# Tensor-engine issue code for the gate and up products: the start-up case moved into its own function, the matmul call shared, one helper renamed

A Trainium2 kernel in raw Bass, reviewed for correctness before it was run.

## The reference

~~~python
import numpy as np
import jax
import jax.numpy as jnp
def _softmax(x, axis=-1):
    return jax.nn.softmax(x, axis=axis)
def _gelu(x):
    return jax.nn.gelu(x, approximate=True)
def _silu(x):
    return jax.nn.silu(x)
def _sigmoid(x):
    return jax.nn.sigmoid(x)
def _layernorm(x, axis=-1, eps=1e-05):
    m = jnp.mean(x, axis=axis, keepdims=True)
    v = jnp.var(x, axis=axis, keepdims=True)
    return (x - m) / jnp.sqrt(v + eps)
def _scatter_add(tgt, idx, src, axis=0):
    return tgt.at[idx].add(src)
def _segment_sum(src, seg, n):
    return jax.ops.segment_sum(src, seg, n)
kernel_name = 'mk_cond_resid_d1_seqx_r4_d18104'
def setup_inputs(seed: int=0):
    np.random.seed(seed)
    _w = jnp.asarray
    def _rec_inputs():
        import jax
        import jax.numpy as jnp
        _rk = jax.random.key(seed)
        x = -0.0005207 + 1.001 * jax.random.normal(jax.random.fold_in(_rk, 1), (64, 64, 256), jnp.float32)
        _lenS = 64 - jax.random.randint(jax.random.fold_in(_rk, 7), (64,), 0, max(1, 64 // 4) + 1, jnp.int32)
        _lenS2 = 64 - jax.random.randint(jax.random.fold_in(_rk, 8), (64,), 0, max(1, 64 // 4) + 1, jnp.int32)
        fside_Bx8_0 = jax.random.uniform(jax.random.fold_in(_rk, 11), (64, 8), jnp.float32, 0.0, 0.556406)
        condB_sharedgateprob = jax.random.uniform(jax.random.fold_in(_rk, 12), (64,), jnp.float32, 0.0, 0.794948)
        return (x, fside_Bx8_0, condB_sharedgateprob)
    x, fside_Bx8_0, condB_sharedgateprob = _rec_inputs()
    def _L0_cond_setup():
        import jax, jax.numpy as jnp
        import numpy as np
        E, B, S, D, F = (8, 2, 256, 256, 1024)
        key = jax.random.key(seed)
        ks = jax.random.split(key, 9)
        sc_d = 1.0 / np.sqrt(D)
        sc_f = 1.0 / np.sqrt(F)
        hidden_states = jax.random.normal(ks[0], (B, S, D), dtype=jnp.float32)
        gating_probs = jax.nn.softmax(jax.random.normal(ks[1], (B, E), dtype=jnp.float32), axis=-1)
        shared_gate_prob = jax.nn.sigmoid(jax.random.normal(ks[2], (B, 1), dtype=jnp.float32))
        Wg = jax.random.normal(ks[3], (E, D, F), dtype=jnp.float32) * sc_d
        Wu = jax.random.normal(ks[4], (E, D, F), dtype=jnp.float32) * sc_d
        Wd = jax.random.normal(ks[5], (E, F, D), dtype=jnp.float32) * sc_f
        Sg = jax.random.normal(ks[6], (D, F), dtype=jnp.float32) * sc_d
        Su = jax.random.normal(ks[7], (D, F), dtype=jnp.float32) * sc_d
        Sd = jax.random.normal(ks[8], (F, D), dtype=jnp.float32) * sc_f
        return {'hidden_states': hidden_states, 'gating_probs': gating_probs, 'shared_gate_prob': shared_gate_prob, 'Wg': Wg, 'Wu': Wu, 'Wd': Wd, 'Sg': Sg, 'Su': Su, 'Sd': Sd}
    _L0_cond_all = _L0_cond_setup()
    _L0_cond_in = {k: v for k, v in _L0_cond_all.items() if k in ('Wg', 'Wu', 'Wd', 'Sg', 'Su', 'Sd')}
    del _L0_cond_all
    return {'x': x, 'fside_Bx8_0': fside_Bx8_0, 'condB_sharedgateprob': condB_sharedgateprob, 'L0_cond_Wg': _L0_cond_in['Wg'], 'L0_cond_Wu': _L0_cond_in['Wu'], 'L0_cond_Wd': _L0_cond_in['Wd'], 'L0_cond_Sg': _L0_cond_in['Sg'], 'L0_cond_Su': _L0_cond_in['Su'], 'L0_cond_Sd': _L0_cond_in['Sd']}
def reference(x, fside_Bx8_0, condB_sharedgateprob, L0_cond_Wg, L0_cond_Wu, L0_cond_Wd, L0_cond_Sg, L0_cond_Su, L0_cond_Sd):
    import jax
    import jax.numpy as jnp
    def _L0_cond_ref(hidden_states, gating_probs, shared_gate_prob, Wg, Wu, Wd, Sg, Su, Sd):
        import jax, jax.numpy as jnp
        import numpy as np
        E, B, S, D, F = (8, 2, 256, 256, 1024)
        h = hidden_states
        g = jnp.einsum('bsd,edf->ebsf', h, Wg)
        u = jnp.einsum('bsd,edf->ebsf', h, Wu)
        expert_outs = jnp.einsum('ebsf,efd->ebsd', jax.nn.silu(g) * u, Wd)
        expert_output = jnp.einsum('be,ebsd->bsd', gating_probs, expert_outs)
        shared = jnp.einsum('bsf,fd->bsd', jax.nn.silu(h @ Sg) * (h @ Su), Sd)
        sg = shared_gate_prob[:, :, None]
        return (1.0 - sg) * expert_output + sg * shared
    x = x + _L0_cond_ref(x, fside_Bx8_0, condB_sharedgateprob[:, None], L0_cond_Wg, L0_cond_Wu, L0_cond_Wd, L0_cond_Sg, L0_cond_Su, L0_cond_Sd)
    return x
_drawn_inputs = setup_inputs
def setup_inputs(seed=0):
    import zlib
    import numpy as np
    out = dict(_drawn_inputs(seed))
    spreads = {}
    factors = {}
    for name, (base, spread) in spreads.items():
        noise = np.random.default_rng([zlib.crc32(name.encode()), seed]).standard_normal(out[name].shape)
        drawn = base * np.exp(spread * noise) if base else spread * noise
        out[name] = jnp.asarray(drawn.astype(out[name].dtype))
    for name, factor in factors.items():
        out[name] = (out[name] * factor).astype(out[name].dtype)
    return out
~~~

## The kernel before

This version passed the check below.

~~~python
from contextlib import ExitStack
import concourse.bass as bass
from concourse import mybir
F32 = mybir.dt.float32
F32R = mybir.dt.float32r
ALU = mybir.AluOpType
ACT = mybir.ActivationFunctionType
P = 128
TB = 512
WARM = 7
def not_first(b):
    return not (isinstance(b, int) and b == 0)
def moe_program(nc, x_dram, gating_dram, shared_dram, w_dram, out_dram):
    NT, _, K, _ = x_dram.shape
    NE, NF, _, SLICE = w_dram.shape
    BATCH = shared_dram.shape[0]
    SEQ = NT * TB // BATCH
    BPB = TB // SEQ
    NB = NE * NT
    D = K * P
    with ExitStack() as ctx:
        def sb(name, shape, dt=F32):
            return ctx.enter_context(nc.sbuf_tensor(name, shape, dt))
        def sem(name):
            return ctx.enter_context(nc.semaphore(name))
        out_acc = sb("out_acc", [P, NT * K * TB])
        x_hi = sb("x_hi", [P, NT * K * TB], F32R)
        x_lo = sb("x_lo", [P, NT * K * TB], F32R)
        w_stage = sb("w_stage", [P, NF, SLICE])
        w_hi = sb("w_hi", [P, NF, SLICE], F32R)
        w_lo = sb("w_lo", [P, NF, SLICE], F32R)
        h = sb("h", [P, 2, TB])
        h_hi = sb("h_hi", [P, 2, TB], F32R)
        h_lo = sb("h_lo", [P, 2, TB], F32R)
        scaled = sb("scaled", [P, K * TB])
        zero = sb("zero", [P, 1])
        silu_of_zero = sb("silu_of_zero", [P, 1])
        warm = sb("warm", [P, TB], F32R)
        gates = sb("gates", [P, BATCH, NE - 1])
        coef = sb("coef", [P, NE * BATCH])
        one_minus = sb("one_minus", [P, BATCH])
        g_ps = ctx.enter_context(nc.psum_tensor("g_ps", [P, 2, TB], F32))
        u_ps = ctx.enter_context(nc.psum_tensor("u_ps", [P, 2, TB], F32))
        down_ps = ctx.enter_context(nc.psum_tensor("down_ps", [P, K, TB], F32))
        x0_landed = [sem(f"x0_landed{k}") for k in range(K)]
        w0_gate_landed = sem("w0_gate_landed")
        w0_rest_landed = sem("w0_rest_landed")
        x_landed = [sem(f"x_landed{t}") for t in range(1, NT)]
        w_landed = [sem(f"w_landed{s}") for s in range(NF)]
        gates_landed = sem("gates_landed")
        gates_step = sem("gates_step")
        coef_ready = sem("coef_ready")
        zero_set = sem("zero_set")
        warm_set = sem("warm_set")
        x0_hi_done = sem("x0_hi_done")
        x0_ready = sem("x0_ready")
        w0_gate_hi_done = sem("w0_gate_hi_done")
        w0_gate_ready = sem("w0_gate_ready")
        w0_rest_hi_done = sem("w0_rest_hi_done")
        x_hi_done = sem("x_hi_done")
        x_ready = sem("x_ready")
        w_hi_done = sem("w_hi_done")
        w_ready = sem("w_ready")
        g_done = sem("g_done")
        u_done = sem("u_done")
        silu_done = sem("silu_done")
        h_done = sem("h_done")
        h_hi_done = sem("h_hi_done")
        h_lo_done = sem("h_lo_done")
        down_done = sem("down_done")
        scaled_done = sem("scaled_done")
        acc_done = sem("acc_done")
        last_down = sem("last_down")
        last_scaled = sem("last_scaled")
        last_acc = sem("last_acc")
        stored = sem("stored")
        block = ctx.enter_context(nc.Block())
        XB = K * TB
        GATE = K * P
        @block.sync
        def _(sp):
            def load_x(t):
                sp.dma_start(out_acc[:, t * XB:(t + 1) * XB],
                             x_dram[t].rearrange("p k n -> p (k n)")).then_inc(x_landed[t - 1], 16)
            sp.dma_start(w_stage[:, 0, :GATE], w_dram[0, 0][:, :GATE]).then_inc(w0_gate_landed, 16)
            sp.dma_start(out_acc[:, TB:XB], x_dram[0][:, 1:].rearrange("p k n -> p (k n)")).then_inc(x0_landed[1], 16)
            for s in range(1, NF):
                sp.dma_start(w_stage[:, s, :], w_dram[0, s]).then_inc(w_landed[s], 16)
            sp.dma_start(gates[:].rearrange("p b e -> p (b e)"),
                         gating_dram.rearrange("b e -> (b e)").partition_broadcast(P)).then_inc(gates_landed, 16)
            sp.dma_start(coef[:, (NE - 1) * BATCH:], shared_dram.partition_broadcast(P)).then_inc(gates_landed, 16)
            for t in range(1, NT):
                load_x(t)
            with sp.Fori(1, NE) as e:
                for s in range(NF):
                    sp.wait_ge(w_ready, (e - 1) * NF + (s + 1))
                    sp.dma_start(w_stage[:, s, :],
                                 w_dram[bass.ds(e, 1), s].rearrange("a p n -> (a p) n")).then_inc(w_landed[s], 16)
            for t in range(NT - 1):
                sp.wait_ge(acc_done, NB - NT + t + 1)
                sp.dma_start(out_dram[t].rearrange("p k n -> p (k n)"),
                             out_acc[:, t * XB:(t + 1) * XB]).then_inc(stored, 16)
            for d in range(K):
                sp.wait_ge(last_acc, d + 1)
                c = (NT - 1) * XB + d * TB
                sp.dma_start(out_dram[NT - 1][:, d], out_acc[:, c:c + TB]).then_inc(stored, 16)
            sp.wait_ge(stored, 16 * (NT - 1 + K))
        @block.gpsimd
        def _(pool):
            def split_x(t):
                c = slice(t * XB, (t + 1) * XB)
                pool.wait_ge(x_landed[t - 1], 16)
                nc.gpsimd.tensor_copy(x_hi[:, c], out_acc[:, c]).then_inc(x_hi_done, 1)
                pool.wait_ge(x_hi_done, t)
                nc.gpsimd.tensor_tensor(x_lo[:, c], out_acc[:, c], x_hi[:, c].bitcast(F32),
                                        ALU.subtract).then_inc(x_ready, 1)
            def split_slice(s, done):
                nc.gpsimd.tensor_tensor(w_hi[:, s, :], w_stage[:, s, :], zero[:, 0:1].to_broadcast([P, SLICE]),
                                        ALU.subtract).then_inc(w_hi_done, 1)
                pool.wait_ge(w_hi_done, done + 1)
                nc.gpsimd.tensor_tensor(w_lo[:, s, :], w_stage[:, s, :], w_hi[:, s, :].bitcast(F32),
                                        ALU.subtract).then_inc(w_ready, 1)
            nc.gpsimd.memset(zero[:], 0.0).then_inc(zero_set, 1)
            for s in range(1, NF):
                pool.wait_ge(w_landed[s], 16)
                nc.gpsimd.tensor_copy(w_hi[:, s, :], w_stage[:, s, :]).then_inc(w_hi_done, 1)
            pool.wait_ge(x_ready, 1)
            for t in range(1, NT):
                split_x(t)
            pool.wait_ge(zero_set, 1)
            with pool.Fori(1, NE) as e:
                for s in range(NF):
                    pool.wait_ge(w_landed[s], e * 16 + (16 if s else 0))
                    pool.wait_ge(down_done, e * (NT * NF) + (s + 1 - NF))
                    split_slice(s, e * NF + (s - 1))
        @block.tensor
        def _(pe):
            def product(out, weight, hi, lo, first, last):
                nc.tensor.matmul(out, weight[0], hi, start=first, stop=False)
                nc.tensor.matmul(out, weight[0], lo, start=False, stop=False)
                return nc.tensor.matmul(out, weight[1], hi, start=False, stop=last)
            def tile(s, c):
                return w_hi[:, s, c * P:(c + 1) * P], w_lo[:, s, c * P:(c + 1) * P]
            def up(s, b, t):
                first = s == 0 and not not_first(b)
                if not first:
                    pe.wait_ge(w_ready, (b // NT) * NF + (s + 1))
                if s == 0 and not first:
                    pe.wait_ge(x_ready, t + 1)
                for ps, read, done, c0 in ((g_ps, silu_done, g_done, 0), (u_ps, h_done, u_done, K)):
                    if s >= 2 or not_first(b):
                        pe.wait_ge(read, b * NF + (s - 1))
                    if first:
                        pe.wait_ge(*((w0_gate_ready, 1) if c0 == 0 else (w_ready, 1)))
                    for k in range(K):
                        if first and c0 == 0:
                            pe.wait_ge(*((x0_ready, k + 1) if k < K - 1 else (x_ready, 1)))
                        col = t * XB + k * TB
                        last = product(ps[:, s % 2, :], tile(s, c0 + k), x_hi[:, bass.ds(col, TB)],
                                       x_lo[:, bass.ds(col, TB)], k == 0, k == K - 1)
                    last.then_inc(done, 1)
            def down(s, b, parts=False):
                pe.wait_ge(h_lo_done, b * NF + (s + 1))
                if s == 0 and not_first(b):
                    pe.wait_ge(scaled_done, b)
                for d in range(K):
                    last = product(down_ps[:, d, :], tile(s, 2 * K + d), h_hi[:, s % 2, :], h_lo[:, s % 2, :],
                                   s == 0, s == NF - 1)
                    if parts:
                        last.then_inc(last_down, 1)
                if not parts:
                    last.then_inc(down_done, 1)
            def rest(b, t):
                for s in range(1, NF):
                    up(s, b, t)
                    down(s - 1, b)
            def whole(b):
                rest(b, b % NT)
                up(0, b + 1, (b + 1) % NT)
                down(NF - 1, b)
            pe.wait_ge(warm_set, 1)
            for _ in range(WARM):
                nc.tensor.matmul(down_ps[:, 0, :], warm[:, :P], warm[:], start=True, stop=True)
            up(0, 0, 0)
            whole(0)
            with pe.Fori(1, NB - 1) as b:
                whole(b)
            rest(NB - 1, NT - 1)
            down(NF - 1, NB - 1, parts=True)
        @block.scalar
        def _(act):
            def step(s, b):
                early = s < 2 and not not_first(b)
                act.wait_ge(g_done, b * NF + (s + 1))
                if not early:
                    act.wait_ge(h_lo_done, b * NF + (s - 1))
                nc.scalar.activation(h[:, s % 2, :], g_ps[:, s % 2, :], ACT.Silu).then_inc(silu_done, 1)
                act.wait_ge(h_done, b * NF + (s + 1))
                if not early:
                    act.wait_ge(down_done, b * NF + (s - 1))
                nc.scalar.copy(h_hi[:, s % 2, :], h[:, s % 2, :]).then_inc(h_hi_done, 1)
            def rest(b):
                for s in range(1, NF):
                    step(s, b)
            act.dma_start(out_acc[:, :TB], x_dram[0][:, 0]).then_inc(x0_landed[0], 16)
            act.dma_start(w_stage[:, 0, GATE:], w_dram[0, 0][:, GATE:]).then_inc(w0_rest_landed, 16)
            act.wait_ge(warm_set, 1)
            nc.scalar.activation(silu_of_zero[:], warm[:, 0:1].bitcast(F32), ACT.Silu)
            for k in range(K):
                act.wait_ge(x0_landed[k], 16)
                nc.scalar.copy(x_hi[:, k * TB:(k + 1) * TB], out_acc[:, k * TB:(k + 1) * TB]).then_inc(x0_hi_done, 1)
            act.wait_ge(w0_rest_landed, 16)
            nc.scalar.copy(w_hi[:, 0, GATE:], w_stage[:, 0, GATE:]).then_inc(w0_rest_hi_done, 1)
            step(0, 0)
            rest(0)
            with act.Fori(1, NB) as b:
                step(0, b)
                rest(b)
        @block.vector
        def _(dve):
            def step(s, b):
                dve.wait_ge(u_done, b * NF + (s + 1))
                dve.wait_ge(silu_done, b * NF + (s + 1))
                nc.vector.tensor_tensor(h[:, s % 2, :], u_ps[:, s % 2, :], h[:, s % 2, :],
                                        ALU.mult).then_inc(h_done, 1)
                dve.wait_ge(h_hi_done, b * NF + (s + 1))
                nc.vector.tensor_tensor(h_lo[:, s % 2, :], h[:, s % 2, :], h_hi[:, s % 2, :].bitcast(F32),
                                        ALU.subtract).then_inc(h_lo_done, 1)
            def finish(b, t):
                dve.wait_ge(down_done, b * NF + NF)
                c = coef[:, bass.ds(b * BPB, BPB)]
                c = bass.AP(c.tensor, c.offset, [c.ap[0], [0, K], c.ap[1], [0, SEQ]])
                split = "p (k b n) -> p k b n"
                nc.vector.tensor_tensor(scaled[:].rearrange(split, k=K, b=BPB),
                                        down_ps[:].rearrange("p k (b n) -> p k b n", b=BPB), c,
                                        ALU.mult).then_inc(scaled_done, 1)
                acc = out_acc[:, bass.ds(t * XB, XB)]
                dve.wait_ge(scaled_done, b + 1)
                nc.vector.tensor_tensor(acc, acc, scaled[:], ALU.add).then_inc(acc_done, 1)
            def lo(dst, whole, hi, done):
                nc.vector.tensor_tensor(dst, whole, hi.bitcast(F32), ALU.subtract).then_inc(done, 1)
            def slice_lo(s):
                dve.wait_ge(w_hi_done, s)
                lo(w_lo[:, s, :], w_stage[:, s, :], w_hi[:, s, :], w_ready)
            def coefficients():
                dve.wait_ge(gates_landed, 32)
                shared = coef[:, (NE - 1) * BATCH:]
                nc.vector.tensor_scalar(one_minus[:], shared, -1.0, 1.0, ALU.mult, ALU.add).then_inc(gates_step, 1)
                dve.wait_ge(gates_step, 1)
                for e in range(NE - 1):
                    last = nc.vector.tensor_tensor(coef[:, e * BATCH:(e + 1) * BATCH], gates[:, :, e], one_minus[:],
                                                   ALU.mult)
                last.then_inc(coef_ready, 1)
            nc.vector.memset(warm[:].bitcast(F32), 0.0).then_inc(warm_set, 1)
            dve.wait_ge(w0_gate_landed, 16)
            nc.vector.tensor_copy(w_hi[:, 0, :GATE], w_stage[:, 0, :GATE]).then_inc(w0_gate_hi_done, 1)
            dve.wait_ge(w0_gate_hi_done, 1)
            lo(w_lo[:, 0, :GATE], w_stage[:, 0, :GATE], w_hi[:, 0, :GATE], w0_gate_ready)
            for k in range(K):
                dve.wait_ge(x0_hi_done, k + 1)
                c = slice(k * TB, (k + 1) * TB)
                lo(x_lo[:, c], out_acc[:, c], x_hi[:, c], x0_ready if k < K - 1 else x_ready)
            dve.wait_ge(w0_rest_hi_done, 1)
            lo(w_lo[:, 0, GATE:], w_stage[:, 0, GATE:], w_hi[:, 0, GATE:], w_ready)
            for s in range(NF):
                if s + 1 < NF:
                    slice_lo(s + 1)
                step(s, 0)
            coefficients()
            step(0, 1)
            dve.wait_ge(coef_ready, 1)
            finish(0, 0)
            with dve.Fori(1, NB - 1) as b:
                for s in range(1, NF):
                    step(s, b)
                step(0, b + 1)
                finish(b, b % NT)
            for s in range(1, NF):
                step(s, NB - 1)
            for d in range(K):
                dve.wait_ge(last_down, d + 1)
                part = scaled[:, d * TB:(d + 1) * TB]
                c = coef[:, (NB - 1) * BPB:]
                c = bass.AP(c.tensor, c.offset, [c.ap[0], c.ap[1], [0, SEQ]])
                split = "p (b n) -> p b n"
                nc.vector.tensor_tensor(part.rearrange(split, b=BPB), down_ps[:, d, :].rearrange(split, b=BPB), c,
                                        ALU.mult).then_inc(last_scaled, 1)
                acc = out_acc[:, (NT - 1) * XB + d * TB:(NT - 1) * XB + (d + 1) * TB]
                dve.wait_ge(last_scaled, d + 1)
                nc.vector.tensor_tensor(acc, acc, part, ALU.add).then_inc(last_acc, 1)
def kernel(x, fside_Bx8_0, condB_sharedgateprob, L0_cond_Wg, L0_cond_Wu, L0_cond_Wd, L0_cond_Sg, L0_cond_Su,
           L0_cond_Sd):
    import numpy as np
    import concourse.bacc as bacc
    from concourse.bass_utils import run_bass_kernel_spmd
    x, gating, shared, wg, wu, wd, sg, su, sd = (np.asarray(a) for a in (
        x, fside_Bx8_0, condB_sharedgateprob, L0_cond_Wg, L0_cond_Wu, L0_cond_Wd, L0_cond_Sg, L0_cond_Su,
        L0_cond_Sd))
    D, F = sg.shape
    K, NF, NE = D // P, F // P, wg.shape[0] + 1
    NT = x.size // D // TB
    xt = np.ascontiguousarray(x.reshape(NT, TB, K, P).transpose(0, 3, 2, 1))
    def columns(w, s):
        w = np.concatenate([w, s[None]]).reshape(NE, K, P, NF, P)
        return w.transpose(0, 3, 2, 1, 4)
    down = np.concatenate([wd, sd[None]]).reshape(NE, NF, P, K, P)
    w = np.concatenate([columns(wg, sg), columns(wu, su), down], axis=3)
    w = np.ascontiguousarray(w.reshape(NE, NF, P, 3 * K * P))
    nc = bacc.Bacc("TRN2", target_bir_lowering=False, num_devices=1)
    arrays = {"x_t": xt, "gating": np.ascontiguousarray(gating), "shared": np.ascontiguousarray(shared), "w": w}
    aps = [nc.dram_tensor(n, a.shape, F32, kind="ExternalInput").ap() for n, a in arrays.items()]
    out = nc.dram_tensor("out", xt.shape, F32, kind="ExternalOutput").ap()
    moe_program(nc, *aps, out)
    r = run_bass_kernel_spmd(nc, [arrays], core_ids=[0])
    got = r.results[0]["out"]
    return got.transpose(0, 3, 2, 1).reshape(x.shape)
~~~

## The change

The rewrite separates the very first gate/up product from the steady-state `up`. `up` then carries only the ordinary waits, and `first_up` spells out the staggered start: gate weights, x chunk by chunk, then the remaining weights. The operand slicing for one contraction chunk moves into `up_product`, which both functions share, and `whole` becomes `block_of`. The instruction stream on the tensor queue is meant to stay as it was.

~~~diff
--- before.py
+++ after.py
@@ -140,26 +140,34 @@
                 nc.tensor.matmul(out, weight[0], lo, start=False, stop=False)
                 return nc.tensor.matmul(out, weight[1], hi, start=False, stop=last)
             def tile(s, c):
                 return w_hi[:, s, c * P:(c + 1) * P], w_lo[:, s, c * P:(c + 1) * P]
+            def up_product(ps, s, c0, k, t):
+                x = bass.ds(t * XB + k * TB, TB)
+                return product(ps[:, s % 2, :], tile(s, c0 + k), x_hi[:, x], x_lo[:, x], k == 0, k == K - 1)
             def up(s, b, t):
-                first = s == 0 and not not_first(b)
-                if not first:
-                    pe.wait_ge(w_ready, (b // NT) * NF + (s + 1))
-                if s == 0 and not first:
+                pe.wait_ge(w_ready, (b // NT) * NF + (s + 1))
+                if s == 0:
                     pe.wait_ge(x_ready, t + 1)
                 for ps, read, done, c0 in ((g_ps, silu_done, g_done, 0), (u_ps, h_done, u_done, K)):
                     if s >= 2 or not_first(b):
                         pe.wait_ge(read, b * NF + (s - 1))
-                    if first:
-                        pe.wait_ge(*((w0_gate_ready, 1) if c0 == 0 else (w_ready, 1)))
                     for k in range(K):
-                        if first and c0 == 0:
-                            pe.wait_ge(*((x0_ready, k + 1) if k < K - 1 else (x_ready, 1)))
-                        col = t * XB + k * TB
-                        last = product(ps[:, s % 2, :], tile(s, c0 + k), x_hi[:, bass.ds(col, TB)],
-                                       x_lo[:, bass.ds(col, TB)], k == 0, k == K - 1)
+                        last = up_product(ps, s, c0, k, t)
                     last.then_inc(done, 1)
+            def first_up():
+                pe.wait_ge(w0_gate_ready, 1)
+                for k in range(K):
+                    if k < K - 1:
+                        pe.wait_ge(x0_ready, k + 1)
+                    else:
+                        pe.wait_ge(x_ready, 1)
+                    last = up_product(g_ps, 0, 0, k, 0)
+                last.then_inc(g_done, 1)
+                pe.wait_ge(w_ready, 1)
+                for k in range(K):
+                    last = up_product(u_ps, 0, K, k, 0)
+                last.then_inc(u_done, 1)
             def down(s, b, parts=False):
                 pe.wait_ge(h_lo_done, b * NF + (s + 1))
                 if s == 0 and not_first(b):
                     pe.wait_ge(scaled_done, b)
@@ -173,19 +181,19 @@
             def rest(b, t):
                 for s in range(1, NF):
                     up(s, b, t)
                     down(s - 1, b)
-            def whole(b):
+            def block_of(b):
                 rest(b, b % NT)
                 up(0, b + 1, (b + 1) % NT)
                 down(NF - 1, b)
             pe.wait_ge(warm_set, 1)
             for _ in range(WARM):
                 nc.tensor.matmul(down_ps[:, 0, :], warm[:, :P], warm[:], start=True, stop=True)
-            up(0, 0, 0)
-            whole(0)
+            first_up()
+            block_of(0)
             with pe.Fori(1, NB - 1) as b:
-                whole(b)
+                block_of(b)
             rest(NB - 1, NT - 1)
             down(NF - 1, NB - 1, parts=True)
         @block.scalar
         def _(act):
~~~

## The check

The check is the build for the chip, then a run in the instruction-level simulator with its race detector on. The run must end, and the outputs must be finite and agree with the reference within bounds. The ways it can end:

A. it passes
B. a data race: two accesses to the same memory (SBUF, PSUM or DRAM) that nothing orders, a PSUM bank conflict among them
C. a semaphore race: a wait that different increments can meet, or an increment or clear that is not ordered with a wait and can change what the wait sees
D. deadlock or hang: instructions wait on each other for ever, whether the build finds the cycle, the simulator stops, or the run times out
E. NaN or inf turns up in an output or on the way
F. wrong values: finite, but they differ from the reference by more than the check allows
G. a read of memory that was never written or still holds another tile's data, or an access out of bounds
H. the build refuses the kernel: no space, an operand or instruction that the hardware rules do not allow, or a check of the builder such as low-precision accumulation
I. the chip stops the program with an error

## The review, before the run

Sizes: D=256 gives K=2. F=1024 gives NF=8. NE=9, NT=4096/512=8, NB=72, XB=1024, GATE=256. Only the `@block.tensor` body changes, so the question is whether the PE queue still holds the same waits, matmuls and increments in the same order.

**First product (least trusted place).** The old `up(0, 0, 0)` skipped both leading waits and the PSUM read wait. It then issued:
- `w0_gate_ready>=1`, `x0_ready>=1`, three matmuls
- `x_ready>=1`, three matmuls, `g_done+1`
- `w_ready>=1`, six matmuls, `u_done+1`

`first_up` emits exactly this. With K=2, k=0 takes `pe.wait_ge(x0_ready, k + 1)` and k=1 takes `pe.wait_ge(x_ready, 1)`. The gate call `up_product(g_ps, 0, 0, k, 0)` reads columns 0..255, the GATE part guarded by `w0_gate_ready`. The up call uses c0=K and reads columns 256..511. Those are guarded by `w_ready>=1`, which DVE raises after waiting on `w0_rest_hi_done`. ACT's `x_hi` writes reach PE through `x0_hi_done`, then DVE's `x0_ready` or `x_ready`.

**Other calls of `up`.** The waits on `w_ready` and, for s=0, `x_ready` are now unconditional. No remaining call has s=0 with b the integer 0. `rest(0, 0)` starts at s=1, and `block_of(0)` calls `up(0, 1, 1)`, where the old `first` was already false. So no wait is added or lost. `(b // NT) * NF + (s + 1)` is 9 for block 8, slice 0, and peaks at 72, the total supplied. `x_ready` reaches 8 and the largest wait is 8.

**Increment counts.** `g_done` and `u_done` each get 1 from `first_up`, 8 from each of blocks 0..70 and 7 from the last `rest`: 1+568+7=576=72·8. ACT and DVE wait up to 576. `down_done` gets 71·8+7=575, and its largest waiter is ACT at 71·8+6=574. The last `down` goes to `last_down`, once per d, as before.

**PSUM reuse.** `if s >= 2 or not_first(b)` still guards each refill. For slice s of block b the wait is b·8+s−1, meaning slice s−2, the previous user of buffer `s % 2`, has been read. For `up(0, b + 1, …)` it is (b+1)·8−1, which is slice 6 of block b and has the same parity. Slices 0 and 1 of block 0 use fresh buffers. `down_ps` keeps `scaled_done>=b`, and the warm-up matmuls precede it on the same queue.

**Accumulation.** `up_product` passes `k == 0` and `k == K - 1` unchanged, so each group starts once and stops once. `g_ps` and `u_ps` buffers are one 2 KiB bank each and `down_ps` has one bank per d, so no `start` clears another open group. That follows the Trainium skill's PSUM page, where a first matmul clears the written bits of its whole bank. Six banks are used in total.

**Dynamic slice.** `x = bass.ds(t * XB + k * TB, TB)` is built once and used for both `x_hi` and `x_lo`. The old code built two slices from one `col` expression, so the expression was already shared. The offset is evaluated inside the same loop body and nothing rewrites `b` between the two uses. For t=7, k=1 the slice ends at 7·1024+512+512=8192, the tensor width.

**Names.** The local `x` shadows nothing used in `moe_program`. `block_of` does not touch `block`, and the `whole` parameter of DVE's `lo` is separate. No call to the old `whole` remains. `XB`, `K` and `tile` are in scope.

**Untouched.** Weight reload still waits on `w_ready` for SP and `down_done` for Pool. The h buffers, gating coefficients, stores, dtypes and the hi/lo split are as in the version that passed. SBUF is about 190 KiB per partition.

Every suspicion ends in an identical instruction sequence. What is left is the small chance that a reused slice object behaves differently.

A 96%, B 1%, C 0.5%, D 0.5%, E 0.2%, F 0.6%, G 0.4%, H 0.7%, I 0.1%.

Forecast: A

## The result

The version passed the check.

## Why

The earlier version passed the check. The diff touches only the `@block.tensor` body and, worked out by hand, leaves the PE queue unchanged. With K=2, NF=8, NT=8 and NB=72, the places that could have moved are these.

**Start-up order.** `first_up` waits `w0_gate_ready, 1`, then `x0_ready, 1`, and issues three matmuls. It then waits `x_ready, 1`, issues three more and increments `g_done`. After `pe.wait_ge(w_ready, 1)` it issues six matmuls and increments `u_done`. The old `up(0, 0, 0)` gave the same list. The gate call reads columns 0 to 255 of slice 0, and the up call reads columns 256 to 511. DVE raises `w_ready` for the latter only after `w0_rest_hi_done`. Without that wait, the up matmuls could read `w_hi[:, 0, GATE:]` before ACT had written it (not run).

**Unconditional waits in `up`.** `up` now always waits on `w_ready`, and on `x_ready` when `s == 0`. Its remaining calls are `rest`, which starts at s=1, and `up(0, b + 1, ...)`, where the block is at least 1. In each of them the old `first` was already false, so no wait was added or dropped. `w_ready` is asked for at most 72, which is the total supplied (8 from DVE, 64 from Pool). `x_ready` is asked for at most 8, one from DVE and seven from Pool.

**Increment counts.** `g_done` and `u_done` each get 1 + 71·8 + 7 = 576, the largest value waited on. Had `last.then_inc(u_done, 1)` been left out of `first_up`, each earlier wait on `u_done` would have been met one call of `up` later. The final total would be 575. In DVE code order, `step(7, 71)` waits for `u_done` 576. In PE code order, `down(7, 71)` comes after the last `up` and waits for `h_lo_done`, which that DVE step produces. Both would wait for ever (not run).

**PSUM reuse.** `if s >= 2 or not_first(b)` is kept. For `up(0, 1, 1)` it asks for 7 on `silu_done` before the gate matmuls and 7 on `h_done` before the up matmuls. That is the read of slice 6, the previous user of slot 0. Reduced to `s >= 2`, this wait would be gone for the next block's slice 0, but `down(6, 0)` stands before it on the PE queue and waits for `h_lo_done` 7, which comes after both reads of slice 6, so by the code the bank would still be read first (not run).

**Accumulation.** `k == 0` and `k == K - 1` reach `product` unchanged. Each group keeps one start and one stop, and each slot of `g_ps` and `u_ps` fills one bank.

**Slices and names.** `x = bass.ds(t * XB + k * TB, TB)` serves both operands, and its largest end is 8192, the tensor width. `block_of` does not collide with `block`.

Only the verdict is given: no emitted instruction list and no run with a part left out. The identity of the two streams is therefore a reading of the code. That one slice object may safely serve two access patterns is consistent with the pass but not isolated by it. Any difference in running time is not shown.

## On a chip

The pass rests on the simulator and its race detector, and nothing shown is a run on a chip. By the Trainium skill's PSUM page, two engines on one bank and quadrant at once raise an error on silicon, so the semaphore waits on `g_ps`, `u_ps` and `down_ps` must hold there under real timing. How closely the float32r hi/lo products on silicon match the simulator's is also open.

## The review in hindsight

The forecast was right. The deciding step was to write out what `up(0, 0, 0)` used to emit and lay it beside `first_up`, then to check every remaining call: "No remaining call has s=0 with b the integer 0." The first part shows the special case was carried over whole. The second shows that the waits made unconditional were already taken at every surviving call. The totals, 576 for `g_done` and `u_done` and 575 for `down_done` against a largest wait of 574, show that no wait on these three semaphores asks for more than is supplied; that no new cycle arises rests on the unchanged order. The review also kept its remaining doubt on the one new construct, the slice object used twice. No real flaw stands out.

## What to carry to other kernels

When a special case is pulled out of a shared function, write the waits, instructions and increments of the old special call in order and compare them with the new function. Then list every remaining caller and check that the condition now removed was already constant there. Recount each semaphore over all trips, because a lost increment in a start-up path can surface only at the last wait.
